# A change to a kernel

A Trainium2 kernel in raw Bass. Each change is traced through the code before it is run; then its result is given, and at the end why.

## The inputs

From the reference program:

~~~python
kernel_name = 'mk_decoder_postln_d4_seqx_r8_f991a1'
~~~

The reference program's inputs, by name, type and shape:

~~~text
x: float32 [4, 512, 128]
ctx_1024: float32 [4, 154, 128]
mask_BxSxS2_fk1: float32 [4, 512, 154]
L0_attn_Wq: float32 [128, 128]
L0_attn_bq: float32 [128]
L0_attn_Wk: float32 [128, 128]
L0_attn_bk: float32 [128]
L0_attn_Wv: float32 [128, 128]
L0_attn_bv: float32 [128]
L0_attn_dist_emb: float32 [255, 8]
L0_attn_Wo: float32 [128, 128]
L0_attn_bo: float32 [128]
L0_attn_ln_gamma: float32 [128]
L0_attn_ln_beta: float32 [128]
L0_xattn_w_q: float32 [16, 128, 64]
L0_xattn_w_k: float32 [16, 128, 64]
L0_xattn_w_v: float32 [16, 128, 64]
L0_xattn_w_o: float32 [16, 64, 128]
L0_ffn_w1: float32 [512, 128]
L0_ffn_conv_w: float32 [512, 1, 3]
L0_ffn_conv_b: float32 [512]
L0_ffn_w2: float32 [128, 512]
L1_attn_W_Q: float32 [512, 128]
L1_attn_W_K: float32 [512, 128]
L1_attn_W_V: float32 [512, 128]
L1_attn_W_g_w: float32 [512, 128]
L1_attn_W_g_b: float32 [512]
L1_attn_W_O: float32 [128, 512]
L1_attn_decay_log: float32 [8]
L1_xattn_Wq: float32 [128, 128]
L1_xattn_bq: float32 [128]
L1_xattn_Wk: float32 [128, 128]
L1_xattn_bk: float32 [128]
L1_xattn_Wv: float32 [128, 128]
L1_xattn_bv: float32 [128]
L1_ffn_router_w: float32 [8, 128]
L1_ffn_experts_bias: float32 [8]
L1_ffn_w1: float32 [8, 128, 256]
L1_ffn_w3: float32 [8, 128, 256]
L1_ffn_w2: float32 [8, 256, 128]
L1_ffn_sw1: float32 [1, 128, 256]
L1_ffn_sw3: float32 [1, 128, 256]
L1_ffn_sw2: float32 [1, 256, 128]
L2_attn_W_qkv: float32 [128, 384]
L2_attn_b_qkv: float32 [384]
L2_attn_W_out: float32 [128, 128]
L2_attn_b_out: float32 [128]
L2_xattn_Wq_c: float32 [128, 128]
L2_xattn_bq_c: float32 [128]
L2_xattn_Wk_s: float32 [128, 128]
L2_xattn_bk_s: float32 [128]
L2_xattn_Wv_s: float32 [128, 128]
L2_xattn_bv_s: float32 [128]
L2_xattn_Wq_s: float32 [128, 128]
L2_xattn_bq_s: float32 [128]
L2_xattn_Wk_c: float32 [128, 128]
L2_xattn_bk_c: float32 [128]
L2_xattn_Wv_c: float32 [128, 128]
L2_xattn_bv_c: float32 [128]
L2_xattn_Wg: float32 [128, 256]
L2_xattn_bg: float32 [128]
L2_ffn_Wg: float32 [128, 8]
L2_ffn_W1: float32 [8, 128, 256]
L2_ffn_W2: float32 [8, 256, 128]
L3_attn_Wqkv: float32 [128, 384]
L3_attn_Wo: float32 [128, 128]
L3_ffn_wg: float32 [32, 128]
L3_ffn_w1: float32 [32, 128, 128]
L3_ffn_w2: float32 [32, 128, 128]
L3_ffn_w3: float32 [32, 128, 128]
L3_ffn_sw1: float32 [128, 128]
L3_ffn_sw2: float32 [128, 128]
L3_ffn_sw3: float32 [128, 128]
~~~

## The kernel

This version passes the check below. Parts that the changes do not touch are left out, as marked.

~~~python
from contextlib import ExitStack, contextmanager
import concourse.bass as bass
from concourse import mybir
F32 = mybir.dt.float32
BF16 = mybir.dt.bfloat16
I32 = mybir.dt.int32
ALU = mybir.AluOpType
ACT = mybir.ActivationFunctionType
AX = mybir.AxisListType
P = 128
BATCH = 4
SEQ = 512
# ... lines 13 to 21 left out
    def __init__(self, eng, sem, done=0):
        self.eng, self.sem, self.done, self.n = eng, sem, done, 0
# ... lines 24 to 30 left out
    def sem(name):
        sems.append(nc.alloc_semaphore(name))
        return sems[-1]
# ... lines 34 to 36 left out
def add_and_norm(nc, k, name):
    with layer(nc) as sem, nc.Block() as block:
        added = sem(name + "_added")
        counted = sem(name + "_counted")
# ... lines 41 to 83 left out
        def _(act):
            for b in range(BATCH):
                act.wait_ge(x_turned, b + 1)
                nc.scalar.copy(k.xT[:, b * SEQ:(b + 1) * SEQ], k.ps[:, b, :])
# ... lines 88 to 96 left out
def experts(nc, k, name, n, weights, gated_unit, func, scratch):
    cols = 384 if gated_unit else 256
    with layer(nc) as sem, nc.Block() as block:
# ... lines 100 to 106 left out
        w = scratch[:, 0:2 * cols].rearrange("p (s c) -> p s c", s=2)
# ... lines 108 to 112 left out
        def _(sp):
            def load(e, s, again=True):
                if again:
                    sp.wait_ge(y_summed, 4 * e - 2)
                sp.dma_start(w[:, s:s + 1, :], weights[bass.ds(e, 1), :, :].rearrange("e p c -> p e c")).then_inc(slot_loaded[s], 16)
# ... lines 118 to 125 left out
        def _(pe):
            def up(u, c, s, first_wait):
# ... lines 128 to 130 left out
                xc = k.xT[:, c * SEQ:(c + 1) * SEQ]
# ... lines 132 to 135 left out
            def down(u, c, s):
                pe.wait_ge(hidden_ready, u + 3)
                pe.wait_ge(y_added, u + 1)
                for t in range(TPB):
                    mm = nc.tensor.matmul(k.ps[:, 4 + c % 2, t * P:(t + 1) * P], hidden[:, c % 2, t * P:(t + 1) * P], w[:, s, cols - P:cols], start=True, stop=True)
# ... lines 141 to 150 left out
                if i + 1 < 4 * rest:
                    s, c = divmod(i + 1, 4)
                    up(8 * pairs + i + 1, c, s, 16 * (pairs + 1))
                down(8 * pairs + i, i % 4, i // 4)
        @block.scalar
        def _(act):
            def chunk(u, c):
                act.wait_ge(up_ready, u + 1)
                if gated_unit:
                    act.wait_ge(hidden_ready, u + 1)
                    nc.scalar.activation(acted[:, c % 2, :], k.ps[:, c % 2, :], func).then_inc(act_ready, 1)
                else:
                    act.wait_ge(y_summed, u + 1)
                    nc.scalar.activation(hidden[:, c % 2, :], k.ps[:, c % 2, :], func).then_inc(hidden_ready, 1)
            act.sem_inc(hidden_ready, 2)
            with act.Fori(0, pairs) as j:
                for i in range(8):
                    chunk(8 * j + i, i % 4)
            for i in range(4 * rest):
                chunk(8 * pairs + i, i % 4)
        @block.vector
        def _(dve):
            def gate(u, c):
                if gated_unit:
                    dve.wait_ge(act_ready, u + 1)
                    dve.wait_ge(y_summed, u + 1)
                    nc.vector.tensor_tensor(hidden[:, c % 2, :], acted[:, c % 2, :], k.ps[:, 2 + c % 2, :], ALU.mult).then_inc(hidden_ready, 1)
            def add(u, e, c):
                dve.wait_ge(y_summed, u + 3)
                for t in range(TPB):
                    row = c * TPB + t
                    ins = nc.vector.scalar_tensor_tensor(out=k.y[:, row, :], in0=k.ps[:, 4 + c % 2, t * P:(t + 1) * P],
                                                         scalar=k.gates[:, row, bass.ds(e, 1)], in1=k.y[:, row, :],
                                                         op0=ALU.mult, op1=ALU.add)
                ins.then_inc(y_added, 1)
            dve.sem_inc(y_added, 2)
            nc.vector.memset(k.y[:], 0.0).then_inc(y_cleared, 1)
            gate(0, 0)
            with dve.Fori(0, pairs) as j:
                for i in range(8):
                    gate(8 * j + i + 1, (i + 1) % 4)
                    add(8 * j + i, 2 * j + i // 4, i % 4)
            for i in range(4 * rest):
                if i + 1 < 4 * rest:
                    gate(8 * pairs + i + 1, (i + 1) % 4)
                add(8 * pairs + i, 2 * pairs + i // 4, i % 4)
def l0_attn(nc, k):
    H, HD, HG, NI = 16, 8, 8, 16
    RB = SEQ // NI
    LB = P // NI
    NB = RB // 4
    NG = H // HG
    REL = SEQ - NI + P
    SCALE = HD ** -0.5
    at = [0]
    def take(n):
        at[0] += n
        return k.scratch[:, at[0] - n:at[0]]
    w = take(4 * DIM)
    qrep, krep = (take(H * P).rearrange("p (h c) -> p h c", h=H) for _ in range(2))
    repb = take(2 * H)
    cols = take(3)
    rows = take(3 * DIM).rearrange("p (n d) -> p n d", n=3)
    diag = take(NI)
    rel_q, rel_k = take(1024), take(1024)
    rel_t = take(REL)
    qT, kT = take(BATCH * SEQ), take(BATCH * SEQ)
    vT = take(2 * SEQ).rearrange("p (n l) -> p n l", n=2)
    v9 = take(TILES * H * 9).rearrange("p (t h d) -> p t h d", t=TILES, h=H)
    v_b = take(TPB * H * 9).rearrange("p (t h d) -> p t h d", t=TPB, h=H)
    kexp = take(H * SEQ).rearrange("p (g n h i) -> p g n h i", g=NG, n=RB, h=HG)
    qexp = take(HG * P).rearrange("p (n i h) -> p n i h", n=LB, h=HG)
    qhead = take(HG * P).rearrange("p (n i h) -> p n i h", n=LB, h=HG)
    a_rows = take(4 * SEQ).rearrange("p (n r) -> p n r", n=4)
    score = take(H * SEQ).rearrange("p (g h r) -> p g h r", g=NG, h=HG)
    probs = take(HG * SEQ).rearrange("p (h r) -> p h r", h=HG)
    probsT = take(2 * SEQ).rearrange("p (n r) -> p n r", n=2)
    top = take(H).rearrange("p (g h) -> p g h", g=NG)
    rinv = take(HG)
    assert at[0] <= SCRATCH, at[0]
# ... lines 231 to 236 stand in the diff
        proj_copied = sem("l0a_proj_copied")
        v_staged = sem("l0a_v_staged")
        v_turned = sem("l0a_v_turned")
        v_copied = sem("l0a_v_copied")
        kexp_ready = sem("l0a_kexp_ready")
        kexp_taken = sem("l0a_kexp_taken")
        qexp_ready = sem("l0a_qexp_ready")
        qexp_taken = sem("l0a_qexp_taken")
        qhead_ready = sem("l0a_qhead_ready")
        rel_ready = sem("l0a_rel_ready")
        a_ready = sem("l0a_a_ready")
        a_copied = sem("l0a_a_copied")
        a_moved = [sem(f"l0a_a_moved{n}") for n in range(4)]
        b_ready = sem("l0a_b_ready")
        b_added = sem("l0a_b_added")
        dve_step = sem("l0a_dve_step")
        max_ready = sem("l0a_max_ready")
        probs_ready = sem("l0a_probs_ready")
        probs_turned = sem("l0a_probs_turned")
        turned_copied = sem("l0a_turned_copied")
        heads_summed = sem("l0a_heads_summed")
        rinv_ready = sem("l0a_rinv_ready")
        o_ready = sem("l0a_o_ready")
        o_turned = sem("l0a_o_turned")
        oT_copied = sem("l0a_oT_copied")
        y_ready = sem("l0a_y_ready")
        UNITS = NG * TPB
        TURN_AT = (3, 4, 6, 7, 8, 10, 12, 13)
        LAST = BATCH * UNITS
# ... lines 266 to 272 stand in the diff
            with sp.Fori(0, BATCH * TPB) as tile:
                for hg in range(NG):
                    for n in range(LB):
                        sp.wait_ge(a_copied, tile * (NG * LB) + hg * LB + n + 8)
                        if n == 0:
                            sp.wait_ge(probs_ready, tile * (NG * LB) + hg * LB + n + 8)
                        sp.dma_start(score[n * NI:(n + 1) * NI, hg, :, :], a_rows[:, n % 4, :]).then_inc(a_moved[n % 4], 16)
        @block.tensor
        def _(pe):
            pe.sem_inc(b_ready, 1)
            pe.sem_inc(probs_turned, HG)
            pe.sem_inc(heads_summed, HG)
            pe.wait_ge(ones_set, 1)
            def spread_q(tile, hg, it, half):
                pe.wait_ge(qexp_taken, it * 2 + half + 1)
# ... lines 288 to 296 stand in the diff
                    pe.wait_ge(qexp_taken, it * 2 + 3)
                    pe.wait_ge(qhead_ready, it + 1)
                nc.tensor.matmul(k.ps[:, n % 2, :], qhead[:, n, :, :], kT[:, bass.ds(b * SEQ, SEQ)], start=True, stop=False)
                nc.tensor.matmul(k.ps[:, n % 2, :], qexp[:, n, :, :], rel_q[:, bass.ds(t * (-P) + (511 - n * NI), SEQ)], start=False, stop=True).then_inc(a_ready, 1)
            def last_term(tile, hg, base, g):
                pe.wait_ge(b_added, base + g + 1)
                if g == 0:
                    pe.wait_ge(rel_ready, tile + 1)
                for n in range(4):
                    r = 4 * g + n
                    mm = nc.tensor.matmul(k.ps[:, 2 + g % 2, n * P:(n + 1) * P], rel_t[:, (RB - 1 - r) * NI:(RB - 1 - r) * NI + P], kexp[:, hg, r, :, :], start=True, stop=True)
                mm.then_inc(b_ready, 1)
            def turn(base, h):
                pe.wait_ge(probs_ready, base + h + HG + 1)
                pe.wait_ge(turned_copied, base + h - 1)
                for r in range(TPB):
                    mm = nc.tensor.transpose(k.ps[:, 4 + h % 2, r * P:(r + 1) * P], probs[:, h, r * P:(r + 1) * P], k.ident[:])
                mm.then_inc(probs_turned, 1)
            def sum_head(hg, it, base, h):
                pe.wait_ge(turned_copied, base + h + 1)
                if h == 0:
                    pe.wait_ge(o_ready, it)
                for r in range(TPB):
                    mm = nc.tensor.matmul(k.ps[:, 6, h * 9:h * 9 + 9], probsT[:, h % 2, r * P:(r + 1) * P], v_b[:, r, hg * HG + h, :], start=(r == 0), stop=(r == TPB - 1))
                mm.then_inc(heads_summed, 1)
            def unit(b, t, hg, before=True, following=True, k_of=None, v_first=False):
                tile = b * TPB + t
                it = tile * NG + hg
                base = it * HG
                for s in range(16):
                    if s < 8:
                        rows_of(b, t, it, base, s)
                    else:
                        last_term(tile, hg, base, s - 8)
                    if following and s in (8, 9):
                        if k_of is not None and s == 8:
                            pe.wait_ge(kexp_taken, k_of[0] * H + (k_of[1] * HG + 7))
                        spread_q(tile + hg, 1 - hg, it + 1, s - 8)
                    if k_of is not None and s in SPREAD_K_AT:
                        if s == 11:
                            pe.wait_ge(qexp_taken, it * 2 + 5)
                        spread_k(*k_of, SPREAD_K_AT.index(s))
                    if before and s in TURN_AT:
                        turn(base, TURN_AT.index(s))
                    if before and s - 2 in TURN_AT:
                        if s == TURN_AT[0] + 2 and v_first:
                            pe.wait_ge(v_staged, b + 1)
                        sum_head(1 - hg, it, base, TURN_AT.index(s - 2))
# ... lines 345 to 351 stand in the diff
                        mm = nc.tensor.matmul(k.ps[:, b % 2 * 4 + n, :], w[:, n * DIM:(n + 1) * DIM], k.xT[:, b * SEQ:(b + 1) * SEQ], start=True, stop=True)
                    mm.then_inc(proj_ready, 1)
                if b:
                    pe.wait_ge(proj_copied, b)
                    for t in range(TPB):
# ... lines 357 to 367 stand in the diff
                unit(b, 0, 1, v_first=True)
                unit(b, 1, 0)
                with pe.Fori(1, TPB - 1) as t:
                    unit(b, t, 1)
                    unit(b, t + 1, 0)
                unit(b, TPB - 1, 1, k_of=(b + 1, 0))
                unit(b + 1, 0, 0, k_of=(b + 1, 1))
            b = BATCH - 1
            unit(b, 0, 1, v_first=True)
            unit(b, 1, 0)
            with pe.Fori(1, TPB - 1) as t:
                unit(b, t, 1)
                unit(b, t + 1, 0)
            unit(b, TPB - 1, 1, following=False)
            for h in range(HG):
                turn(LAST * HG, h)
                if h:
                    sum_head(1, LAST, LAST * HG, h - 1)
            sum_head(1, LAST, LAST * HG, HG - 1)
            pe.wait_ge(o_ready, LAST + 1)
            for b in range(BATCH):
                for t in range(TPB):
                    mm = nc.tensor.transpose(k.ps[:, b, t * P:(t + 1) * P], o[:, b * TPB + t, :], k.ident[:])
                mm.then_inc(o_turned, 1)
            for b in range(BATCH):
                pe.wait_ge(oT_copied, b + 1)
                for t in range(TPB):
                    mm = nc.tensor.matmul(k.ps[:, 4 + b, t * P:(t + 1) * P], oT[:, (b * TPB + t) * P:(b * TPB + t + 1) * P], w[:, 3 * DIM:4 * DIM], start=True, stop=True)
                mm.then_inc(y_ready, 1)
        @block.gpsimd
        def _(pool):
            nc.gpsimd.memset(v9[:, :, :, 8:9], 1.0).then_inc(ones_set, 1)
            def mask_q(at, hg):
                nc.gpsimd.tensor_tensor(qhead, qT[:, bass.ds(at, P)].rearrange("p (n i) -> p n i", i=NI).unsqueeze(3).to_broadcast([P, LB, NI, HG]),
                                        k.headmask[:, hg * HG:(hg + 1) * HG].unsqueeze(1).unsqueeze(1).to_broadcast([P, LB, NI, HG]), ALU.mult).then_inc(qhead_ready, 1)
            def window(t):
                nc.gpsimd.tensor_tensor(rel_t, rel_k[:, bass.ds(t * P + NI - 1, REL)], k.ones[:, 0:1].to_broadcast([P, REL]), ALU.mult).then_inc(rel_ready, 1)
            def stage_v(tile):
                nc.gpsimd.tensor_tensor(v_b.rearrange("p t h d -> p (t h d)"), v9[:, bass.ds(tile, TPB), :, :].rearrange("p t h d -> p (t h d)"), k.ones[:, 0:1].to_broadcast([P, TPB * H * 9]), ALU.mult).then_inc(v_staged, 1)
            def first_of_tile(tile):
                pool.wait_ge(a_ready, tile * (NG * LB) + LB)
                mask_q(tile * P, 1)
            def second_of_tile(tile, next_t):
                pool.wait_ge(a_ready, tile * (NG * LB) + 2 * LB)
                mask_q(tile * P + P, 0)
                pool.wait_ge(b_ready, tile * (NG * HG) + 2 * HG + 1)
# ... lines 414 to 419 stand in the diff
            first_of_tile(0)
            with pool.Fori(0, BATCH - 1) as b:
                with pool.Fori(0, TPB - 1) as t:
                    second_of_tile(b * TPB + t, t + 1)
                    first_of_tile(b * TPB + t + 1)
                end = (b + 1) * TPB
                second_of_tile(end - 1, 0)
                first_of_tile(end)
                pool.wait_ge(heads_summed, end * (NG * HG) + HG)
                stage_v(end)
            with pool.Fori(0, TPB - 1) as t:
                second_of_tile(t + (BATCH - 1) * TPB, t + 1)
                first_of_tile(t + ((BATCH - 1) * TPB + 1))
        @block.scalar
# ... lines 434 to 440 stand in the diff
                    act.wait_ge(a_moved[n], b32)
                if n >= 4:
                    act.wait_ge(a_moved[n % 4], b32 + 16)
                nc.scalar.copy(a_rows[:, n % 4, :], k.ps[:, n % 2, :]).then_inc(a_copied, 1)
            def exp_head(hg, it, base, h):
                if h % 4 == 0:
                    act.wait_ge(max_ready, it * 2 + h // 4 - 1)
                act.wait_ge(probs_turned, base + h - HG + 1)
                nc.scalar.activation(probs[:, h, :], score[:, hg, h, :], ACT.Exp, bias=top[:, hg, h:h + 1], scale=SCALE).then_inc(probs_ready, 1)
            def unit(tile, hg, scores=True, before=True):
                it = tile * NG + hg
                base, b32 = it * HG, it * 32
                exps_first = (0, 0, 2, 5, 8, 8, 8, 8)
                h = 0
                for n in range(LB):
                    while before and h < exps_first[n]:
                        exp_head(1 - hg, it, base, h)
                        h += 1
                    if scores:
                        copy_rows(base, b32, n, before)
            for b in range(BATCH):
                act.wait_ge(proj_ready, b + 1)
                if b >= 2:
                    act.wait_ge(v_turned, b - 1)
                for n, t in enumerate((qT[:, b * SEQ:(b + 1) * SEQ], kT[:, b * SEQ:(b + 1) * SEQ], vT[:, b % 2, :])):
                    ins = nc.scalar.activation(t, k.ps[:, b % 2 * 4 + n, :], ACT.Identity, bias=cols[:, n:n + 1])
                ins.then_inc(proj_copied, 1)
                act.wait_ge(v_turned, b + 1)
                nc.scalar.copy(v9[:, b * TPB:(b + 1) * TPB, :, 0:8], k.ps[:, b % 2 * 4 + 3, :].rearrange("p (t h d) -> p t h d", t=TPB, h=H)).then_inc(v_copied, 1)
            unit(0, 0, before=False)
            with act.Fori(0, TILES - 1) as tile:
                unit(tile, 1)
                unit(tile + 1, 0)
            unit(TILES - 1, 1)
            unit(TILES, 0, scores=False)
            for b in range(BATCH):
                act.wait_ge(o_turned, b + 1)
                nc.scalar.copy(oT[:, b * SEQ:(b + 1) * SEQ], k.ps[:, b, :]).then_inc(oT_copied, 1)
        @block.vector
        def _(dve):
            dve.sem_inc(kexp_taken, 1)
            dve.sem_inc(qexp_taken, 1)
# ... lines 483 to 489 stand in the diff
                    ins = nc.vector.scalar_tensor_tensor(out=qexp[:, :, :, h], in0=k.ps[:, 7, (h % 4) * P:(h % 4 + 1) * P].rearrange("p (n i) -> p n i", i=NI),
                                                         scalar=repb[:, hg * HG + h:hg * HG + h + 1], in1=diag.unsqueeze(1).to_broadcast([P, LB, NI]), op0=ALU.add, op1=ALU.mult)
                ins.then_inc(qexp_taken, 1)
            def add_last(hg, it, base, g):
                dve.wait_ge(b_ready, base + g + 2)
                if g == 0:
                    for n in range(4):
                        dve.wait_ge(a_moved[n], it * 32 + 32)
                part = score[:, hg, :, g * 4 * NI:(g + 1) * 4 * NI].rearrange("p h (n j) -> p n h j", n=4)
                nc.vector.tensor_tensor(part, k.ps[:, 2 + g % 2, :].rearrange("p (n h j) -> p n h j", n=4, h=HG), part, ALU.add).then_inc(b_added, 1)
            def find_max(hg, it, base):
                dve.wait_ge(b_added, base + HG + 2)
                for half in range(2):
                    part = top[:, hg, half * 4:half * 4 + 4]
                    nc.vector.tensor_reduce(part, score[:, hg, half * 4:half * 4 + 4, :], AX.X, ALU.max, negate=True).then_inc(dve_step, 1)
                    dve.wait_ge(dve_step, it * 2 + half + 1)
                    nc.vector.tensor_scalar(part, part, SCALE, None, ALU.mult).then_inc(max_ready, 1)
            def copy_turned(base, h):
                dve.wait_ge(probs_turned, base + h + 1)
                dve.wait_ge(heads_summed, base + h - 1)
                nc.vector.tensor_copy(probsT[:, h % 2, :], k.ps[:, 4 + h % 2, :]).then_inc(turned_copied, 1)
            def divide(tile, hg, it, base):
                dve.wait_ge(heads_summed, base + HG)
                sums = k.ps[:, 6, 0:HG * 9].rearrange("p (h d) -> p h d", h=HG)
# ... lines 514 to 522 stand in the diff
                it = tile * NG + hg
                base = it * HG
                for s in range(16):
                    if following and s in (8, 9):
                        take_q(1 - hg, it + 1, s - 8)
                    if k_of is not None and s in SPREAD_K_AT:
                        take_k(*k_of, SPREAD_K_AT.index(s))
                    if s >= 9:
                        add_last(hg, it, base, s - 9)
                    if before and s in TURN_AT:
                        copy_turned(base, TURN_AT.index(s))
                add_last(hg, it, base, 7)
                find_max(hg, it, base)
                if before:
                    divide(tile - 1 + hg, 1 - hg, it, base)
# ... lines 538 to 544 stand in the diff
                    unit(b, t, 1)
                    unit(b, t + 1, 0)
                unit(b, TPB - 1, 1, k_of=(b + 1, 0))
                unit(b + 1, 0, 0, k_of=(b + 1, 1))
            b = BATCH - 1
            with dve.Fori(0, TPB - 1) as t:
                unit(b, t, 1)
                unit(b, t + 1, 0)
            unit(b, TPB - 1, 1, following=False)
            for h in range(HG):
                copy_turned(LAST * HG, h)
            divide(TILES - 1, 1, LAST, LAST * HG)
            for b in range(BATCH):
                dve.wait_ge(y_ready, b + 1)
                nc.vector.tensor_copy(k.y[:, b * TPB:(b + 1) * TPB, :], k.ps[:, 4 + b, :].rearrange("p (t d) -> p t d", t=TPB))
    with layer(nc) as sem, nc.Block() as block:
        dve_step = sem("l0n_dve_step")
        squared = sem("l0n_squared")
        centred = sem("l0n_centred")
        var_ready = sem("l0n_var_ready")
        rstd_ready = sem("l0n_rstd_ready")
        sq = k.scratch[:, SCRATCH - TILES * DIM:SCRATCH].rearrange("p (t d) -> p t d", t=TILES)
        stat, y3 = k.ln_stat, k.y
        def row(n):
            return rows[:, n:n + 1, :].to_broadcast([P, TILES, DIM])
        def col(n):
            return stat[:, n, :].unsqueeze(2).to_broadcast([P, TILES, DIM])
        @block.vector
        def _(dve):
            step = Chain(dve, dve_step)
            step(nc.vector.tensor_tensor(y3[:], y3[:], row(0), ALU.add))
            step(nc.vector.tensor_tensor(y3[:], y3[:], k.x[:], ALU.add))
            step(nc.vector.tensor_reduce(stat[:, 0, :], y3[:], AX.X, ALU.add))
            step(nc.vector.tensor_scalar(stat[:, 0, :], stat[:, 0, :], 1.0 / DIM, None, ALU.mult))
            nc.vector.tensor_tensor(y3[:], y3[:], col(0), ALU.subtract).then_inc(centred, 1)
            dve.wait_ge(squared, 1)
            step(nc.vector.tensor_reduce(stat[:, 1, :], sq, AX.X, ALU.add))
            nc.vector.tensor_scalar(stat[:, 1, :], stat[:, 1, :], 1.0 / DIM, 1e-12, ALU.mult, ALU.add).then_inc(var_ready, 1)
            dve.wait_ge(rstd_ready, 1)
            step(nc.vector.tensor_tensor(y3[:], y3[:], col(2), ALU.mult))
            step(nc.vector.tensor_tensor(y3[:], y3[:], row(1), ALU.mult))
            step(nc.vector.tensor_tensor(y3[:], y3[:], row(2), ALU.add))
        @block.scalar
        def _(act):
            act.wait_ge(centred, 1)
            nc.scalar.activation(sq, y3[:], ACT.Square).then_inc(squared, 1)
        @block.gpsimd
        def _(pool):
            pool.wait_ge(var_ready, 1)
            nc.gpsimd.tensor_tensor(stat[:, 2, :], stat[:, 1, :], k.minus_half[:], ALU.pow).then_inc(rstd_ready, 1)
def l0_xattn(nc, k):
    H, HD, U = 16, 64, 4
    UNITS = H // U
    PAIRS = H // 2
    NEG = 1e8
    at = [0]
    def take(n):
        at[0] += n
        return k.scratch[:, at[0] - n:at[0]]
    keys = take(H * BATCH * MEM).rearrange("p (h m) -> p h m", h=H)
    values = take(BATCH * 2 * H * DIM)[:MH].rearrange("p (c h d) -> p c h d", c=2 * BATCH, h=H)
    mask = take(TILES * MEM).rearrange("p (t m) -> p t m", t=TILES)
    left = at[0]
    wk = take(H * HD).rearrange("p (n d) -> p n d", n=PAIRS)
    wqT, wvT, wo = (take(PAIRS * DIM).rearrange("p (n d) -> p n d", n=PAIRS) for _ in range(3))
    kT = take(2 * BATCH * MEM).rearrange("p (n m) -> p n m", n=2)
    vwo = take(H * DIM)
    assert at[0] <= SCRATCH, at[0]
    with layer(nc) as sem, nc.Block() as block:
        w_loaded = sem("l0x_w_loaded")
        kT_ready = sem("l0x_kT_ready")
        kT_copied = sem("l0x_kT_copied")
        keys_ready = sem("l0x_keys_ready")
        keys_copied = sem("l0x_keys_copied")
        vwo_ready = sem("l0x_vwo_ready")
        vwo_copied = sem("l0x_vwo_copied")
        values_ready = sem("l0x_values_ready")
        values_copied = (sem("l0x_values_copied_even"), sem("l0x_values_copied_odd"))
        @block.sync
        def _(sp):
# ... lines 625 to 697 left out
    with layer(nc) as sem, nc.Block() as block:
# ... lines 699 to 718 left out
        def _(pe):
            pe.sem_inc(probs_turned, NB)
            pe.sem_inc(heads_summed, NB)
            def make_scores(b, it, base, t, u):
# ... lines 723 to 725 left out
                for h in range(U):
                    mm = nc.tensor.matmul(k.ps[:, 2 * (u % 2) + h // 2, (h % 2) * MEM:(h % 2 + 1) * MEM], xtile[:, t % 2, :], keys[:, U * u + h, bass.ds(b * MEM, MEM)], start=True, stop=True)
# ... lines 728 to 735 left out
            def sum_heads(b, it, base, t, g):
# ... lines 737 to 739 left out
                for c in range(2 * U):
                    mm = nc.tensor.matmul(y_bank(t), probsT[:, g, c, :], values[:, bass.ds(b * 2 + c % 2, 1), U * g + c // 2, :],
# ... lines 742 to 771 left out
        def _(act):
            act.sem_inc(turned_copied, NB)
            def stage_x(b, t):
                nc.scalar.copy(xtile[:, t % 2, :], k.xT[:, bass.ds(b * SEQ + t * P, P)]).then_inc(x_staged, 1)
# ... lines 776 to 785 left out
            def take_y(it, base, t):
                act.wait_ge(heads_summed, base + NB)
                nc.scalar.copy(k.y[:, bass.ds(it - 1, 1), :], y_bank(t).unsqueeze(1)).then_inc(y_taken, 1)
# ... lines 789 to 810 left out
        def _(dve):
# ... lines 812 to 814 left out
            def find_max(it, u):
# ... lines 816 to 819 left out
                nc.vector.tensor_tensor(m4, scores(u), mask[:, bass.ds(it, 1), :].unsqueeze(1).to_broadcast([P, 2, 2, MEM]), ALU.mult).then_inc(masked, 1)
                dve.wait_ge(masked, base + u + 3)
                nc.vector.tensor_tensor(m4, m4, negm[:, bass.ds(it, 1), :].unsqueeze(1).to_broadcast([P, 2, 2, MEM]), ALU.add).then_inc(lowered, 1)
# ... lines 823 to 837 left out
def l0_ffn(nc, k):
# ... lines 839 to 864 left out
        w_loaded = sem("l0f_w_loaded")
# ... lines 866 to 904 left out
    with layer(nc) as sem, nc.Block() as block:
# ... lines 906 to 963 left out
        def _(dve):
            dve.sem_inc(biased, 2)
            dve.sem_inc(y_taken, 2)
            with dve.Fori(0, BATCH) as b:
                step = Chain(dve, dve_step, b * (7 + 5 * TPB))
                xb = k.x[:, bass.ts(b, TPB), :]
# ... lines 970 to 977 left out
                for t in range(TPB + 2):
# ... lines 979 to 992 left out
                    if t >= 2:
                        g = t - 2
                        dve.wait_ge(y_summed, b * TPB + g + 1)
                        nc.vector.tensor_scalar(k.y[:, bass.ds(b * TPB + g, 1), :], k.ps[:, 5 + g % 2, 0:DIM].unsqueeze(1), hstat[:, g % 2, 0:1], wstat[:, 3:4], ALU.mult, ALU.mult).then_inc(y_taken, 1)
def l1_attn(nc, k):
    H, HD, W = 8, 64, 512
# ... lines 999 to 1021 left out
        w_loaded = sem("l1a_w_loaded")
# ... lines 1023 to 1048 left out
    with layer(nc) as sem, nc.Block() as block:
# ... lines 1050 to 1114 left out
        def _(act):
            act.sem_inc(y_taken, 1)
            with act.Fori(0, BATCH) as b:
                nc.scalar.copy(xb, k.xT[:, bass.ts(b, SEQ)]).then_inc(x_staged, 1)
# ... lines 1119 to 1130 left out
                nc.scalar.copy(k.y[:, bass.ts(b, TPB), :], k.ps[:, 6, :].rearrange("p (t d) -> p t d", t=TPB)).then_inc(y_taken, 1)
# ... lines 1132 to 1163 left out
def l1_xattn(nc, k):
    H, HD, U = 16, 8, 4
    UNITS = H // U
    NB = 4
    with layer(nc) as sem, nc.Block() as block:
        w_loaded = sem("l1x_w_loaded")
        proj_ready = sem("l1x_proj_ready")
        kv_ready = sem("l1x_kv_ready")
        ones_set = sem("l1x_ones_set")
# ... lines 1173 to 1211 left out
        def _(pe):
# ... lines 1213 to 1219 left out
            for n in range(BATCH):
                mm = nc.tensor.matmul(k.ps[:, 2 + n, :], wq, k.xT[:, n * SEQ:(n + 1) * SEQ], start=True, stop=True)
# ... lines 1222 to 1224 left out
            def make_scores(b, it, base, half, u):
# ... lines 1226 to 1230 left out
                for n in range(2):
                    mm = nc.tensor.matmul(k.ps[:, 2 * (u % 2) + n, 0:2 * MEM], qtile[:, half, :], kspread[:, bass.ds(b, 1), U * u + 2 * n:U * u + 2 * n + 2, :], start=True, stop=True)
# ... lines 1233 to 1240 left out
            def sum_heads(b, it, base, half, g):
# ... lines 1242 to 1244 left out
                for c in range(2 * U):
                    h = U * g + c // 2
                    mm = nc.tensor.matmul(k.ps[:, 6 + half, h * 9:h * 9 + 9], probsT[:, g, c, :], v9[:, bass.ds(b, 1), c % 2, h, :], start=(c % 2 == 0), stop=(c % 2 == 1))
# ... lines 1248 to 1277 left out
        def _(act):
# ... lines 1279 to 1285 left out
            def stage_q(at, half):
                nc.scalar.mul(qtile[:, half, :], qT[:, bass.ds(at, P)], HD ** -0.5).then_inc(q_staged, 1)
# ... lines 1288 to 1302 left out
        def _(dve):
# ... lines 1304 to 1320 left out
            def divide(it, base, half):
# ... lines 1322 to 1325 left out
                nc.vector.tensor_tensor(k.y[:, bass.ds(it - 1, 1), :].rearrange("p o (h d) -> p (o h) d", h=H), sums[:, :, 0:8], rinv.unsqueeze(2).to_broadcast([P, H, 8]), ALU.mult).then_inc(o_taken, 1)
# ... lines 1327 to 1342 left out
def l1_ffn(nc, k):
# ... lines 1344 to 1348 left out
    with layer(nc) as sem, nc.Block() as block:
# ... lines 1350 to 1364 left out
        def _(pe):
            pe.wait_ge(router_loaded, 32)
            for t in range(TILES):
                mm = nc.tensor.matmul(k.ps[:, 0, t * E:(t + 1) * E], k.xT[:, t * P:(t + 1) * P], router, start=True, stop=True)
# ... lines 1369 to 1395 left out
def l2_attn(nc, k):
    H, HD, WIN, N = 16, 8, 32, 16
# ... lines 1398 to 1418 left out
    with layer(nc) as sem, nc.Block() as block:
        w_loaded = sem("l2a_w_loaded")
# ... lines 1421 to 1492 left out
        def _(act):
            act.wait_ge(w_loaded, 112)
            act.sem_inc(y_done, 1)
            with act.Fori(0, BATCH) as b:
                act.wait_ge(y_done, b + 1)
                for half in range(2):
                    ins = nc.scalar.copy(xw[:, half:N:2, :], k.xT[:, bass.ds(b * SEQ + half * (WIN // 2), N // 2 * WIN)].rearrange("p (n w) -> p n w", w=WIN))
# ... lines 1500 to 1509 left out
        def _(dve):
            dve.wait_ge(w_loaded, 112)
            with dve.Fori(0, BATCH) as b:
# ... lines 1513 to 1529 left out
                step(nc.vector.tensor_tensor(k.y[:, bass.ts(b, TPB), :], k.ps[:, 5, :].rearrange("p (t d) -> p t d", t=TPB), outb.unsqueeze(1).to_broadcast([P, TPB, DIM]), ALU.add))
                dve.sem_inc(y_done, 1)
def l2_xattn(nc, k):
# ... lines 1533 to 1539 left out
    cols = take(4)
# ... lines 1541 to 1559 left out
    with layer(nc) as sem, nc.Block() as block:
        w_loaded = sem("l2x_w_loaded")
# ... lines 1562 to 1564 left out
        def _(sp):
            sp.dma_start(w.rearrange("p (n d) -> p n d", n=8), k.a["l2x_w"]).then_inc(w_loaded, 16)
            sp.dma_start(cols, k.a["l2x_cols"]).then_inc(w_loaded, 16)
# ... lines 1568 to 1579 left out
        def _(act):
            act.wait_ge(ctx_ready, 1)
            for i, (t, c) in enumerate(((ksT, 1), (qsT, 2))):
                nc.scalar.activation(t.rearrange("p (n m) -> p n m", n=2), k.ps[:, 2 * i:2 * i + 2, 0:2 * MEM], ACT.Identity, bias=cols[:, c:c + 1])
# ... lines 1584 to 1587 left out
    with layer(nc) as sem, nc.Block() as block:
# ... lines 1589 to 1613 left out
        def tiles(bank):
            return bank.rearrange("p (t d) -> p t d", t=TPB)
        @block.tensor
        def _(pe):
            with pe.Fori(0, BATCH) as b:
# ... lines 1619 to 1626 left out
                for t in range(TPB):
                    nc.tensor.matmul(k.ps[:, 3 + t // 2, (t % 2) * MEM:(t % 2 + 1) * MEM], qcT[:, t * P:(t + 1) * P], ksT[:, bass.ts(b, MEM)], start=True, stop=True)
# ... lines 1629 to 1642 left out
                for t in range(TPB):
                    for a in range(2):
                        nc.tensor.matmul(k.ps[:, 5, t * P:(t + 1) * P], p1T[:, a, t * P:(t + 1) * P], vs[:, bass.ds(b * 2 + a, 1), :], start=(a == 0), stop=(a == 1))
# ... lines 1646 to 1668 left out
        def _(act):
            act.sem_inc(y_done, 1)
            with act.Fori(0, BATCH) as b:
                act.wait_ge(y_done, b + 1)
                nc.scalar.copy(vsb, vs[:, bass.ts(b, 2), :])
                nc.scalar.copy(qsb.rearrange("p a m -> p (a m)"), qsT[:, bass.ts(b, MEM)])
                nc.scalar.copy(xb, k.xT[:, bass.ts(b, SEQ)]).then_inc(x_staged, 1)
                act.wait_ge(qk_ready, b + 1)
                nc.scalar.activation(qcT, k.ps[:, 0, :], ACT.Identity, bias=cols[:, 0:1])
                nc.scalar.activation(kcT, k.ps[:, 1, :], ACT.Identity, bias=cols[:, 3:4]).then_inc(qk_copied, 1)
# ... lines 1679 to 1695 left out
        def _(dve):
            with dve.Fori(0, BATCH) as b:
# ... lines 1698 to 1724 left out
                step(nc.vector.tensor_tensor(k.y[:, bass.ts(b, TPB), :], tiles(diff), tiles(s2i), ALU.add))
                dve.sem_inc(y_done, 1)
def l2_ffn(nc, k):
# ... lines 1728 to 1736 left out
    with layer(nc) as sem, nc.Block() as block:
# ... lines 1738 to 1743 left out
        counted = sem("l2f_counted")
# ... lines 1745 to 1758 left out
        def _(pe):
            pe.wait_ge(router_loaded, 16)
            for t in range(TILES):
                mm = nc.tensor.matmul(k.ps[:, 0, t * E:(t + 1) * E], k.xT[:, t * P:(t + 1) * P], router, start=True, stop=True)
# ... lines 1763 to 1829 left out
def l3_attn(nc, k):
    H, HD, NS = 16, 8, 4
# ... lines 1832 to 1853 left out
    with layer(nc) as sem, nc.Block() as block:
        w_loaded = sem("l3a_w_loaded")
        ones_set = sem("l3a_ones_set")
# ... lines 1857 to 1870 left out
        def _(pe):
            pe.wait_ge(w_loaded, 48)
            for b in range(BATCH):
                xb = k.xT[:, b * SEQ:(b + 1) * SEQ]
# ... lines 1875 to 1910 left out
    with layer(nc) as sem, nc.Block() as block:
# ... lines 1912 to 1982 left out
        def _(pool):
            def stage_q(at):
                nc.gpsimd.tensor_tensor(qtile[:, 0, :], qT[:, bass.ds(at, P)], k.ones[:], ALU.mult).then_inc(q_staged, 1)
# ... lines 1986 to 1988 left out
            def stage_k(at):
                nc.gpsimd.tensor_tensor(k_b, kT[:, bass.ds(at, SEQ)], k.ones[:, 0:1].to_broadcast([P, SEQ]), ALU.mult).then_inc(k_staged, 1)
            def spread(h):
                nc.gpsimd.tensor_tensor(kspread[:, h, :], k_b, k.headmask[:, h:h + 1].to_broadcast([P, SEQ]), ALU.mult).then_inc(k_spread, 1)
            def stage_v(at):
                nc.gpsimd.tensor_tensor(v_b.rearrange("p t h d -> p (t h d)"), v9[:, bass.ds(at, TPB), :, :].rearrange("p t h d -> p (t h d)"), k.ones[:, 0:1].to_broadcast([P, TPB * H * 9]), ALU.mult).then_inc(v_staged, 1)
# ... lines 1995 to 2053 left out
        def _(dve):
# ... lines 2055 to 2063 left out
            def divide(at, done, it, u, half):
# ... lines 2065 to 2068 left out
                nc.vector.tensor_tensor(o[:, bass.ds(at, 1), half * 64:(half + 1) * 64].rearrange("p o (h d) -> p (o h) d", h=HH), sums[:, :, 0:8], rinv[:, half, 0:HH].unsqueeze(2).to_broadcast([P, HH, 8]), ALU.mult).then_inc(o_taken, 1)
# ... lines 2070 to 2088 left out
def l3_xattn(nc, k):
    with layer(nc) as sem, nc.Block() as block:
# ... lines 2091 to 2098 left out
        def _(pe):
            for b in range(BATCH):
                if b:
                    pe.wait_ge(gated_ready, b)
                for a in range(2):
                    mm = nc.tensor.matmul(k.ps[:MH, a, :], k.ctxT[:, b * MEM + a * MH:b * MEM + (a + 1) * MH],
                                          k.xT[:, b * SEQ:(b + 1) * SEQ], start=True, stop=True)
# ... lines 2106 to 2130 left out
def l3_ffn(nc, k):
# ... lines 2132 to 2138 left out
    with layer(nc) as sem, nc.Block() as block:
# ... lines 2140 to 2145 left out
        counted = sem("l3f_counted")
# ... lines 2147 to 2155 left out
        def _(pe):
            pe.wait_ge(router_loaded, 16)
            for t in range(TILES):
                mm = nc.tensor.matmul(k.ps[:, 0, t * E:(t + 1) * E], k.xT[:, t * P:(t + 1) * P], router, start=True, stop=True)
# ... lines 2160 to 2211 left out
def decoder(nc, a, out, first=0, last=12):
    ctx = ExitStack()
    with ctx:
# ... lines 2215 to 2218 left out
        k.xT = ctx.enter_context(nc.sbuf_tensor("x_turned", [P, BATCH * SEQ], F32))
        k.ctx = ctx.enter_context(nc.sbuf_tensor("ctx_rows", [P, BATCH, 2, DIM], F32))
# ... lines 2221 to 2227 left out
        k.before = ctx.enter_context(nc.sbuf_tensor("before", [P, P], F32))
        k.desc = ctx.enter_context(nc.sbuf_tensor("desc", [P, 32], F32))
        k.gates = ctx.enter_context(nc.sbuf_tensor("gates", [P, TILES, 33], F32))
        k.scratch = ctx.enter_context(nc.sbuf_tensor("scratch", [P, SCRATCH], F32))
        k.ps = ctx.enter_context(nc.psum_tensor("banks", [P, 8, 512], F32))
# ... lines 2233 to 2255 left out
def prologue(nc, k, ctx):
    a = k.a
    with layer(nc) as sem, nc.Block() as block:
# ... lines 2259 to 2290 left out
        def _(dve):
            for b in range(BATCH):
                dve.wait_ge(turned, b + 1)
                nc.vector.tensor_copy(k.xT[:, b * SEQ:(b + 1) * SEQ], k.ps[:, b, :])
# ... lines 2295 to 2305 left out
def rest_laid_out(np, a):
# ... lines 2307 to 2347 left out
    a["l0a_w"] = np.concatenate([a["L0_attn_W" + n] for n in "qkvo"], 1)
    a["l0a_cols"] = np.stack([a["L0_attn_b" + n] for n in "qkv"], 1)
# ... lines 2350 to 2352 left out
    a["l0a_repb"] = np.concatenate([np.tile(a["L0_attn_b" + n].reshape(16, 8).T, (16, 1)) for n in "qk"], 1)
# ... lines 2354 to 2383 left out
~~~

## The check

Each version is built for the chip and then run in the instruction-level simulator with its race detector on. The run must end, and the outputs must be finite and agree with the reference within bounds. A version can fail by a data race, a semaphore race, a deadlock, NaN or inf, wrong values, a read of memory that it has not written, or a refusal by the build. The simulator fills memory that was never written with NaN and refuses most reads of bytes that still belong to an earlier tile. The race detector takes semaphore waits and drains, with what follows from them, as order. Queue order serves between TensorE's matmuls and transposes, except in the row-tile case below; on another engine it does not order a compute instruction's write after an earlier compute instruction's read, whatever the distance. It also counts as data races, when nothing orders them, two engines on one PSUM bank and 32-partition quadrant, reads included; two matmuls from different row tiles of one tiling mode into one bank and quadrant; and two Pool instructions in which different Q7 cores both read or both write the same 16 partitions, the cores being counted from each operand's start partition. A wait on an engine's compute instruction covers its earlier compute instructions. Most reads of SBUF or PSUM bytes last written under another tensor's name are refused, padding included.

## Change 1, to the kernel above

~~~diff
--- before.py
+++ after.py
@@ -231,6 +231,7 @@
     o = k.y
     oT = kexp.rearrange("p g n h i -> p (g n h i)")[:, 0:TILES * DIM]
     with layer(nc) as sem, nc.Block() as block:
+        proj_loaded = sem("l0a_proj_loaded")
         w_loaded = sem("l0a_w_loaded")
         ones_set = sem("l0a_ones_set")
         proj_ready = sem("l0a_proj_ready")
@@ -266,7 +267,9 @@
         SPREAD_K_AT = (2, 3, 4, 5, 6, 7, 11, 13)
         @block.sync
         def _(sp):
-            for t, src in ((w, "l0a_w"), (qrep, "l0a_qrep"), (krep, "l0a_krep"), (repb, "l0a_repb"), (cols, "l0a_cols"),
+            for t, src in ((w, "l0a_w"), (cols, "l0a_cols")):
+                sp.dma_start(t, k.a[src]).then_inc(proj_loaded, 16)
+            for t, src in ((qrep, "l0a_qrep"), (krep, "l0a_krep"), (repb, "l0a_repb"),
                            (diag, "l0a_diag"), (rel_q[:, 0:1023], "l0a_rel_q"), (rel_k[:, 0:1023], "l0a_rel_k")):
                 sp.dma_start(t, k.a[src]).then_inc(w_loaded, 16)
             sp.dma_start(rows, k.a["l0a_rows"].unsqueeze(0).to_broadcast([P, 3, DIM])).then_inc(w_loaded, 16)
@@ -288,9 +291,10 @@
                 for h in range(4):
                     mm = nc.tensor.matmul(k.ps[:, 7, h * P:(h + 1) * P], qrep[:, hg * HG + half * 4 + h, :], k.xT[:, bass.ds(tile * P, P)], start=True, stop=True)
                 mm.then_inc(qexp_ready, 1)
-            def spread_k(b, hg, n):
-                pe.wait_ge(kexp_taken, b * H + (hg * HG + n + 1))
-                nc.tensor.matmul(k.ps[:, 7, :], krep[:, hg * HG + n, :], k.xT[:, bass.ds(b * SEQ, SEQ)], start=True, stop=True).then_inc(kexp_ready, 1)
+            def spread_k(b, hg, n, bank=7):
+                if bank == 7:
+                    pe.wait_ge(kexp_taken, b * H + (hg * HG + n + 1))
+                nc.tensor.matmul(k.ps[:, bank, :], krep[:, hg * HG + n, :], k.xT[:, bass.ds(b * SEQ, SEQ)], start=True, stop=True).then_inc(kexp_ready, 1)
             def rows_of(b, t, it, base, n):
                 pe.wait_ge(a_copied, base + n + 6)
                 if n == 0:
@@ -345,7 +349,7 @@
                 if k_of is not None:
                     pe.wait_ge(kexp_taken, k_of[0] * H + (k_of[1] * HG + HG + 1))
             pe.wait_ge(ones_set, 1)
-            pe.wait_ge(w_loaded, 144)
+            pe.wait_ge(proj_loaded, 32)
             for b in range(BATCH + 1):
                 if b < BATCH:
                     for n in range(3):
@@ -357,11 +361,14 @@
                         mm = nc.tensor.transpose(k.ps[:, (b - 1) % 2 * 4 + 3, t * P:(t + 1) * P], vT[:, (b - 1) % 2, t * P:(t + 1) * P], k.ident[:])
                     mm.then_inc(v_turned, 1)
             pe.wait_ge(v_copied, BATCH)
+            pe.wait_ge(w_loaded, 112)
             for half in range(2):
                 spread_q(0, 0, 0, half)
             pe.wait_ge(qexp_taken, 3)
-            for h in range(HG):
-                spread_k(0, 0, h)
+            for n in range(HG):
+                if n >= 4:
+                    pe.wait_ge(kexp_taken, n - 2)
+                spread_k(0, 0, n, bank=n % 4)
             pe.wait_ge(kexp_taken, HG + 1)
             unit(0, 0, 0, before=False, k_of=(0, 1))
             with pe.Fori(0, BATCH - 1) as b:
@@ -414,6 +421,7 @@
                 window(next_t)
             pool.wait_ge(proj_copied, BATCH)
             mask_q(0, 0)
+            pool.wait_ge(w_loaded, 112)
             window(0)
             pool.wait_ge(v_copied, BATCH)
             stage_v(0)
@@ -434,7 +442,7 @@
         def _(act):
             act.sem_inc(a_copied, 7)
             act.sem_inc(probs_ready, 2 * HG)
-            act.wait_ge(w_loaded, 144)
+            act.wait_ge(proj_loaded, 32)
             def copy_rows(base, b32, n, before):
                 act.wait_ge(a_ready, base + n + 1)
                 if n < 4 and before:
@@ -483,7 +491,7 @@
             dve.sem_inc(b_added, 2)
             dve.sem_inc(turned_copied, HG)
             dve.sem_inc(o_ready, 1)
-            dve.wait_ge(w_loaded, 144)
+            dve.wait_ge(w_loaded, 112)
             def take_q(hg, it, half):
                 dve.wait_ge(qexp_ready, it * 2 + half + 1)
                 for h in range(4 * half, 4 * half + 4):
@@ -514,9 +522,9 @@
                 nc.vector.reciprocal(rinv.unsqueeze(2), sums[:, :, 8:9]).then_inc(rinv_ready, 1)
                 dve.wait_ge(rinv_ready, it)
                 nc.vector.tensor_tensor(o[:, bass.ds(tile, 1), hg * 64:(hg + 1) * 64].rearrange("p o (h d) -> p (o h) d", h=HG), sums[:, :, 0:8], rinv.unsqueeze(2).to_broadcast([P, HG, 8]), ALU.mult).then_inc(o_ready, 1)
-            def take_k(b, hg, n):
+            def take_k(b, hg, n, bank=7):
                 dve.wait_ge(kexp_ready, b * H + (hg * HG + n + 1))
-                nc.vector.scalar_tensor_tensor(out=kexp[:, hg, :, n, :], in0=k.ps[:, 7, :].rearrange("p (n i) -> p n i", i=NI),
+                nc.vector.scalar_tensor_tensor(out=kexp[:, hg, :, n, :], in0=k.ps[:, bank, :].rearrange("p (n i) -> p n i", i=NI),
                                                scalar=repb[:, H + hg * HG + n:H + hg * HG + n + 1], in1=diag.unsqueeze(1).to_broadcast([P, RB, NI]), op0=ALU.add, op1=ALU.mult).then_inc(kexp_taken, 1)
             def unit(b, t, hg, before=True, following=True, k_of=None):
                 tile = b * TPB + t
@@ -538,7 +546,7 @@
             for half in range(2):
                 take_q(0, 0, half)
             for n in range(HG):
-                take_k(0, 0, n)
+                take_k(0, 0, n, bank=n % 4)
             unit(0, 0, 0, before=False, k_of=(0, 1))
             with dve.Fori(0, BATCH - 1) as b:
                 with dve.Fori(0, TPB - 1) as t:
~~~

### Trace

**Step 1. The hunks.**
- `proj_loaded`: one new semaphore in the first `l0_attn` layer.
- sync: `w` and `cols` now count on `proj_loaded`; `qrep, krep, repb, diag, rel_q, rel_k` and `rows` stay on `w_loaded`.
- tensor `spread_k`: new argument `bank`; the internal `kexp_taken` wait applies only for bank 7.
- tensor opening: `w_loaded` 144 becomes `proj_loaded` 32; `w_loaded` 112 is added after `v_copied`; the first eight spreads rotate over banks 0 to 3, with `kexp_taken, n - 2` from n = 4.
- gpsimd: `w_loaded` 112 before `window(0)`.
- scalar: `w_loaded` 144 becomes `proj_loaded` 32.
- vector: `w_loaded` 144 becomes 112; `take_k` gets `bank`, and the first eight calls use `n % 4`.

**Step 2. Load counts.** `proj_loaded` receives two DMAs at 16, so 32. `w_loaded` receives six from the loop (`qrep, krep, repb, diag, rel_q, rel_k`) and one for `rows`: 7 * 16 = 112. The earlier total was 9 * 16 = 144, and 32 + 112 = 144. The Trainium skill's DMA page warns that an intermediate count does not say which bytes have landed. Every wait here is for the full total, so no partial mixture of increments can satisfy it.

**Step 3. Is any loaded buffer read before its wait?**
- `w`: the projection matmuls and the last `w[:, 3 * DIM:4 * DIM]` matmuls, on PE after `proj_loaded` 32.
- `cols`: the ACT `Identity` biases, after ACT's own `proj_loaded` 32.
- `qrep`, `krep`: `spread_q` and `spread_k`, first called after `pe.wait_ge(w_loaded, 112)`.
- `rel_q`: read by the second matmul of `rows_of`, only inside `unit`, later on the same queue.
- `repb`, `diag`: `take_q` and `take_k`, after DVE's `w_loaded` 112.
- `rel_k`: `window`, on Pool. Pool formerly learned of it through `proj_copied`, since ACT had waited for everything. That chain is gone, and `pool.wait_ge(w_loaded, 112)` stands directly before `window(0)`; later windows follow it.
- `rows`: read in the next layer; DVE's 112 covers its arrival.

`mask_q(0, 0)` runs before the new Pool wait. It reads `qT`, written by ACT and covered by `proj_copied, BATCH`, and `k.headmask`, which is none of the moved loads. Nothing is read early.

**Step 4. Do early writes hit loads still in flight?** ACT now writes `qT`, `kT`, `vT` and `v9`, and Pool writes `qhead`, while `qrep` to `rows` may still be landing. Each comes from its own `take(n)`, which advances `at[0]`, so the columns are disjoint.

**Step 5. Are banks 0 to 3 free for the first spreads?** Projection b writes banks `b % 2 * 4 + n`: b = 0 and 2 use 0, 1, 2; b = 1 and 3 use 4, 5, 6. The turned values use `(b - 1) % 2 * 4 + 3`: bank 3 for batches 0 and 2, bank 7 for 1 and 3. ACT reads them all, and its last such read is the copy from bank 7 for b = 3, which raises `v_copied` to 4. `pe.wait_ge(v_copied, BATCH)` therefore covers all ACT reads of banks 0 to 7, because a wait on an engine's compute instruction covers its earlier compute instructions. After that ACT enters `unit(0, 0, before=False)`, whose first `copy_rows` waits `a_ready` 1, raised only by `rows_of`. No second engine besides DVE touches banks 0 to 3 in this window.

**Step 6. The query spreads.** `spread_q(0,0,0,0)` waits `qexp_taken` 1, which `dve.sem_inc(qexp_taken, 1)` gives; half 1 waits 2, raised by the first `take_q`. Both use bank 7. `pe.wait_ge(qexp_taken, 3)` then ends DVE's reads of bank 7.

**Step 7. The rotation by hand.** `kexp_taken` starts at 1 from `dve.sem_inc`; after `take_k` n it is n + 2.
- n = 0, 1, 2, 3: banks 0, 1, 2, 3, no wait, all first uses.
- n = 4: bank 0, waits 4 - 2 = 2, meaning `take_k` 0 has read bank 0.
- n = 5: bank 1, waits 3, so `take_k` 1 is done.
- n = 7: bank 3, waits 5, so `take_k` 3 is done.

Is the constant off by one? Value 2 needs exactly the initial 1 plus take 0, so `n - 2` is exact. Only DVE raises this semaphore, and its takes stand in order.

**Step 8. The reading side.** `take_k(0, 0, n, bank=n % 4)` waits `kexp_ready` n + 1. Each spread increments it once on its own matmul, and the Trainium skill states that matmuls complete in program order. At n = 0 the value 1 means bank 0 is full; at n = 4 the value 5 means bank 0 was refilled; at n = 7 the value 8 means bank 3 was. Both sides compute the same bank. While DVE reads bank 1 for take 1, PE can be writing banks 2, 3 or 0, but not bank 1, because spread 5 waits 3. A same-bank collision is thereby excluded.

**Step 9. Can it deadlock?** PE writes four spreads freely and then needs take 0. DVE needs `qexp_ready` 1 and 2, then `kexp_ready` 1, all issued by PE earlier. Spread 7 needs take 3, which needs spread 3. `pe.wait_ge(kexp_taken, HG + 1)` asks for 9 and gets 1 + 8. The new `w_loaded` waits depend only on the first DMAs of the sync queue, issued before its loop.

**Step 10. Handing banks to the first unit.** `rows_of` writes banks 0 and 1, and `last_term` writes 2 and 3. Its own `a_copied` and `b_added` waits start pre-credited and do not protect against `take_k`. The 9 on `kexp_taken` before `unit(0, 0, 0, ...)` means every rotated read is finished. Inside that unit `spread_k(0, 1, n)` uses the default bank 7 with waits 9, 10, and so on, matching the old numbering; `take_k(*k_of, ...)` also defaults to 7.

**Step 11. The earlier start of the projections.** For b = 2, banks 0 to 2 are rewritten after `pe.wait_ge(proj_copied, 1)` taken at b = 1. The b = 3 transposes into bank 3 follow `proj_copied` 3, which ACT raises after its first `v_copied`. These orders do not use the removed 144 wait.

**Step 12. Legality.** Each spread fills 512 fp32 columns, one whole bank. `take_k` has one PSUM tensor input, with the other operands in SBUF at partition 0. The bank indices are Python integers.

**Step 13. Weighing.** No fault remains. The riskiest new access is the spread for n = 4 to 7 overwriting a rotated bank, closed by `pe.wait_ge(kexp_taken, n - 2)`; next is `window(0)`, closed by Pool's own 112. The forecast is that the version passes.

Verdict before the run: it passes the check (chance of passing: 95 in 100).

### Result

The version passed the check.

## Why change 1 passed

A near version failed with a data race:

~~~text
RaceCondition: Single-core race (core 0)
READ(scratch) without proper synchronization with prior op WRITE(scratch) that updates l0a_w_loaded to 96, but this READ only waited on l0a_w_loaded >= 0 since its last clear or decrement (1 increments before that are not counted). The prior op is SDMA packets on HWDGE queue of SP (qSPDynamicHW) engines 0,1,2,3,4,5,6,7,8,9,10,11,12,13,14,15 (#10 on engine 0).
Prior Instruction I-145 :  SP DMACopy out=[dt.float32@scratch_set+6067:[[42000, 128], [1, 1023]]] in=[dt.float32@in_l0a_rel_k_set:[[1023, 128], [1, 1023]]] queue=qSPDynamicHW mode=Copy oob_is_err=True cce_op=AluOpType.bypass single_packet=False ant_dge_precooked=True  update:S[l0a_w_loaded]+=16
[cut]
~~~

From that version to this one:

~~~diff
--- before.py
+++ after.py
@@ -422,4 +422,5 @@
             pool.wait_ge(proj_copied, BATCH)
             mask_q(0, 0)
+            pool.wait_ge(w_loaded, 112)
             window(0)
             pool.wait_ge(v_copied, BATCH)
~~~

The easiest place to break was Pool's first read of `rel_k`. Before the change Pool had no wait of its own for the loads: `pool.wait_ge(proj_copied, BATCH)` sufficed, because ACT raised `proj_copied` only after `act.wait_ge(w_loaded, 144)`. Now ACT waits only for `proj_loaded` 32 (`w` and `cols`), so that chain says nothing of `rel_k`. `pool.wait_ge(w_loaded, 112)` before `window(0)` restores the order: seven DMAs at 16 make the full total.

The near version lacks exactly that line. Its message names I-145, the DMA from `l0a_rel_k`, whose completion brings `l0a_w_loaded` to 96: it is the sixth, after `qrep`, `krep`, `repb`, `diag` and `rel_q`. The reader had waited only for 0. The printed message does not name that reader; it is likely the `tensor_tensor` in `window(0)`, the first read of `rel_k`.

The deciding rule is in the message, a read needs a wait covering the write, and the Trainium skill's DMA page agrees: only the full increment shows that the data has landed.

The bank rotation is safe as well: `pe.wait_ge(kexp_taken, n - 2)` asks for 2 at n = 4, which is the initial 1 plus take 0.

On a chip. No chip run of this version is shown, and a pass in the simulator leaves that open.

The trace in hindsight. The forecast was right. Step 3 decided it: it saw that Pool formerly learned of `rel_k` through `proj_copied`, that ACT's shorter wait cut this chain, and that the new Pool wait closes it. Recounted: 2 * 16 = 32, 7 * 16 = 112, `kexp_taken` at 2 after take 0 and at 9 after take 7. Steps 5 and 7 to 10 settle the bank rotation from printed lines, and the pass agrees; the near version's run tests only the Pool wait.

To carry over. When a load semaphore is split so that one engine waits for fewer loads, list every engine that learned of the other loads only through that engine's later signals, and check that each has, before its first read, its own full-count wait or a wait on a signal that another engine raised after such a wait.
